# A change to a kernel

A Trainium2 kernel in raw Bass. Each change is traced through the code before it is run; then its result is given, and at the end why.

## The inputs

From the reference program:

~~~python
kernel_name = 'mk_macaron_d4_jaxref_r8_e13a2c'
~~~

The reference program's inputs, by name, type and shape:

~~~text
L0_attn_X: float32 [4, 512, 128]
L0_attn_Wq: float32 [128, 1024]
L0_attn_Wk: float32 [128, 1024]
L0_attn_Wv: float32 [128, 1024]
L0_attn_Wpost: float32 [1024, 128]
L0_ffn_gate_w: float32 [8, 128]
L0_ffn_w1: float32 [8, 128, 512]
L0_ffn_b1: float32 [8, 512]
L0_ffn_w2: float32 [8, 512, 128]
L0_ffn_b2: float32 [8, 128]
L1_attn_ln_g: float32 [128]
L1_attn_ln_b: float32 [128]
L1_attn_w_qkv: float32 [128, 384]
L1_attn_b_qkv: float32 [384]
L1_attn_w_rel: float32 [8, 16]
L1_attn_w_out: float32 [128, 128]
L1_attn_b_out: float32 [128]
L1_ffn_wqkv: float32 [2, 128, 1536]
L1_ffn_q_scale: float32 [2, 64]
L1_ffn_k_scale: float32 [2, 64]
L1_ffn_wo: float32 [2, 512, 128]
L1_ffn_ln_g: float32 [2, 128]
L1_ffn_ln_b: float32 [2, 128]
L1_ffn_w1: float32 [2, 128, 682]
L1_ffn_b1: float32 [2, 682]
L1_ffn_w2: float32 [2, 341, 128]
L1_ffn_b2: float32 [2, 128]
L2_attn_log_dt: float32 [128]
L2_attn_log_A_real: float32 [128, 32]
L2_attn_A_imag: float32 [128, 32]
L2_attn_C_real: float32 [128, 32]
L2_attn_C_imag: float32 [128, 32]
L2_attn_W: float32 [128, 128]
L2_attn_b: float32 [128]
L2_ffn_W_in: float32 [128, 128]
L2_ffn_in_norm_w: float32 [128]
L2_ffn_Wr: float32 [8, 128]
L2_ffn_expert_bias: float32 [8]
L2_ffn_Wg: float32 [8, 512, 128]
L2_ffn_Wu: float32 [8, 512, 128]
L2_ffn_Wd: float32 [8, 128, 512]
L2_ffn_enorm_w: float32 [8, 128]
L2_ffn_out_norm_w: float32 [128]
L2_ffn_W_out: float32 [128, 128]
L3_attn_WQ: float32 [16, 8, 128]
L3_attn_WK: float32 [16, 8, 128]
L3_attn_WV: float32 [16, 8, 128]
L3_attn_WO: float32 [16, 128, 8]
L3_ffn_gate_w: float32 [32, 128]
L3_ffn_w_gate_up: float32 [32, 128, 128]
L3_ffn_w_down: float32 [32, 64, 128]
L3_ffn_shared_w_gate_up: float32 [128, 128]
L3_ffn_shared_w_down: float32 [64, 128]
~~~

## The kernel

This version passes the check below. Parts that the changes do not touch are left out, as marked.

~~~python
import math
import numpy as np
import concourse.bass as bass
from concourse import mybir
from contextlib import ExitStack
F32 = mybir.dt.float32
ALU = mybir.AluOpType
ACT = mybir.ActivationFunctionType
X_AXIS = mybir.AxisListType.X
P = 128
BATCH, SEQ, DIM = 4, 512, 128
TOKENS = BATCH * SEQ
# ... lines 13 to 16 left out
LN_EPS = 1e-5
# ... lines 18 to 47 left out
class Program:
    def __init__(self, nc, ctx, ins, out, scratch):
# ... lines 50 to 52 left out
        self.xn = ctx.enter_context(nc.sbuf_tensor("xn", [P, TILES, DIM], F32))
# ... lines 54 to 61 left out
        self.arena = Arena(ctx.enter_context(nc.sbuf_tensor("arena", [P, floats], F32)), floats)
        self.ps = ctx.enter_context(nc.psum_tensor("ps", [P, 8, 512], F32))
        self.sems, self.blocks = {}, 0
    def sem(self, name):
        if name not in self.sems:
            self.sems[name] = self.ctx.enter_context(self.nc.semaphore(name))
        return self.sems[name]
def bc(ap, n):
    return ap.unsqueeze(2).broadcast_to([ap.shape[0], ap.shape[1], n])
def hold(k, eng, name, value):
    eng.wait_ge(k.sem(name), value)
    eng.sem_inc(k.sem("holds"), 1)
# ... lines 74 to 82 left out
def norm_dve(k, v, n, src, dst, eps=LN_EPS, center=True):
    v.drain()
    for t in range(TILES):
        v.bn_stats(k.stats[:, t, :], src[:, t, :])
    v.drain()
    for t in range(TILES):
        v.bn_aggr(k.moments[:, t, :], k.stats[:, t, :])
    v.drain()
    if not center:
        mean_square(k, v)
    v.tensor_scalar(k.ln_a[:, :], k.moments[:, :, 1], eps, None, ALU.add).then_inc(k.sem("ln_var"), 1)
    v.wait_ge(k.sem("ln_sd"), n + 1)
    v.reciprocal(k.ln_b[:, :], k.ln_b[:, :])
    v.drain()
    for t in range(TILES):
        if center:
            o = v.tensor_scalar(dst[:, t, :], src[:, t, :], k.moments[:, t, 0:1], k.ln_b[:, t:t + 1],
                                ALU.subtract, ALU.mult)
        else:
            o = v.tensor_scalar(dst[:, t, :], src[:, t, :], k.ln_b[:, t:t + 1], None, ALU.mult)
        if t % TPG == TPG - 1:
            o.then_inc(k.sem("ln_done"), 1)
# ... lines 105 to 107 left out
def transpose_pe(k, pe, src, ln=None):
# ... lines 109 to 214 left out
def relu_moe_pe(k, pe, m, n, ln):
    b = relu_moe_layout(k)
    transpose_pe(k, pe, k.xn, ln)
# ... lines 218 to 269 left out
def relu_moe_dve(k, v, m, n, ln):
    b = relu_moe_layout(k)
    norm_dve(k, v, ln, k.x[:, :, :], k.xn[:, :, :])
# ... lines 273 to 402 left out
def attention_pe(k, pe, m, n, ln, c):
# ... lines 404 to 411 left out
    transpose_pe(k, pe, k.xn, ln + (1 if c.bias else 0))
# ... lines 413 to 577 left out
def attention_dve(k, v, m, n, ln, c):
    b = attention_layout(k, c)
    head0, wb = k.att_calls[m] * HEAD_RUNS, k.att_blocks[m]
    norm_dve(k, v, ln, k.x[:, :, :], k.xn[:, :, :])
    if c.bias:
        norm_dve(k, v, ln + 1, k.xn[:, :, :], k.xn[:, :, :])
# ... lines 584 to 600 left out
    def maximum(head, step):
# ... lines 602 to 605 left out
        if c.bias:
# ... lines 607 to 614 left out
            if j == KTILES - 1:
                v.drain()
                v.sem_inc(k.sem("toeplitz_used"), 1)
# ... lines 618 to 659 left out
    if c.bias:
        v.sem_inc(k.sem("toeplitz_used"), c.hold)
    attention_loops(v, c, head0, first_block, begin, iteration)
    if c.blocks > 1:
        v.tensor_tensor(k.x[:, :, :], k.x[:, :, :], k.xn[:, :, :], ALU.add)
# ... lines 665 to 767 left out
def swiglu_pe(k, pe, m, n, ln):
    b = swiglu_layout(k)
    xt = k.xt_calls[m]
    transpose_pe(k, pe, k.xn, ln)
# ... lines 772 to 854 left out
def swiglu_dve(k, v, m, n, ln):
    b = swiglu_layout(k)
    norm_dve(k, v, ln, k.x[:, :, :], k.xn[:, :, :])
# ... lines 858 to 860 left out
    norm_dve(k, v, ln + 1, b["h"], b["h"], F32_EPS, center=False)
# ... lines 862 to 942 left out
    norm_dve(k, v, ln + 2, b["acc"], b["acc"], F32_EPS, center=False)
# ... lines 944 to 1005 left out
def small_pe(k, pe, m, n, ln):
    b = small_layout(k)
    xt = k.xt_calls[m]
    transpose_pe(k, pe, k.xn, ln)
# ... lines 1010 to 1065 left out
def small_dve(k, v, m, n, ln):
    b = small_layout(k)
    norm_dve(k, v, ln, k.x[:, :, :], k.xn[:, :, :])
# ... lines 1069 to 1104 left out
    def body(unit, units, i=None):
        at = (n * UNITS + unit) * GROUPS
        v.wait_ge(k.sem("moe3_down"), at)
        for step in range(units * GROUPS):
# ... lines 1109 to 1118 left out
            if units == 1:
                v.sem_inc(k.sem("moe3_hidden"), 1)
# ... lines 1121 to 1199 left out
def s4d_pe(k, pe, m, n, ln):
# ... lines 1201 to 1203 left out
    xv = k.xn[:, :, :].rearrange("p (b t) d -> p b t d", t=4)
# ... lines 1205 to 1268 left out
def s4d_dve(k, v, m, n, ln):
    b = s4d_layout(k)
    norm_dve(k, v, ln, k.x[:, :, :], k.xn[:, :, :])
# ... lines 1272 to 1349 left out
    with v.Fori(0, CH4 // CHUNK4) as i:
# ... lines 1351 to 1353 left out
        v.sem_inc(k.sem("s4_staged"), 1)
# ... lines 1355 to 1390 left out
    halves = [par[:, :, :CH4], par[:, :, CH4:]]
    a["s4_par"] = c(_np.concatenate([halves[0], halves[0], halves[1], halves[1]], axis=0))
    a["s4_steps"] = _np.concatenate([_np.arange(RSTEP), RSTEP * _np.arange(QSTEPS)]).astype(f)
    turns = _np.repeat(_np.array([[0.25, 0.25, 0.5], [0.0, 0.5, 0.75]]), N2, axis=0)
    a["s4_shifts"] = c(_np.tile(_np.concatenate([turns, turns * TWO_PI], axis=1), (2, 1)).astype(f))
    steps, freq = _np.arange(SEQ), _np.arange(SEQ)
    angle = ((2 * freq[None, :] + 1) * steps[:, None] % (4 * SEQ)) * (TWO_PI / (4 * SEQ))
    both = _np.concatenate([_np.cos(angle), -_np.sin(angle)], axis=1)
    a["dft_forward"] = c(both.reshape(4, P, 2 * SEQ).transpose(1, 0, 2).astype(f))
    a["dft_back"] = c((both.T / SEQ).reshape(8, P, SEQ).transpose(1, 0, 2).astype(f))
    a["s4_w"], a["s4_bias"] = c(i["L2_attn_W"].T), i["L2_attn_b"]
HEADSL, HDL, WINDOW = 8, 64, 64
INNER = HEADSL * HDL
PAIRS = HEADSL // 2
LAYERS = 2
QK_SCALE = 8.0
HID = int(DIM * 4 * 2 / 3)
CH = -(-HID // P)
SEEN = WINDOW + P
HALVES = 2 * TPG
def local_layout(k):
    a = k.arena
    a.reset()
    b = {}
    b["y"] = a.take(TILES, P)
    b["wqkv"] = a.take(3, INNER)
    b["wo"] = a.take(PAIRS, P)
    b["w1"] = a.take(2, CH, P)
    b["w2"] = a.take(CH, P)
    b["vec"] = a.take(2 + 2 * CH)
    b["scales"] = a.take(2, HDL)
    b["b2"] = a.take(P)
    b["mask"] = a.take(2, 2, SEEN)
    b["half"] = a.take(2)
    b["cos"], b["sin"] = a.take(TPG, 2, HDL), a.take(TPG, 2, HDL)
    b["tc"], b["ts"] = a.take(TPG, 2, HDL), a.take(TPG, 2, HDL)
    b["qT"] = a.take(PAIRS, TOKENS)
    b["kT"] = a.take(PAIRS, P + TOKENS)
    b["v"] = a.take(1 + TILES, INNER)
    b["early"] = a.take(2, PAIRS, P)
    temp = a.at
    b["hs"] = a.take(TPG, P)
    b["qk"] = a.take(TPG, 2 * INNER)
    b["qsq"] = a.take(2, 2 * INNER)
    b["norms"] = a.take(2, 2 * HEADSL)
    b["swp"] = a.take(2, 2 * INNER)
    b["qr"] = a.take(2, 2 * INNER)
    a.reset(temp)
    b["qm"] = a.take(2, HEADSL, P)
    b["s"] = a.take(2, 4, SEEN)
    b["p"] = a.take(2, 4, SEEN)
    b["pT"] = a.take(2, 6, P)
    b["negmax"] = a.take(2, 4)
    b["sum"] = a.take(2, HEADSL)
    b["o"] = a.take(2, INNER)
    b["oT"] = a.take(2, INNER)
    a.reset(temp)
    b["ge"] = a.take(2, GROUP)
    b["hid"] = a.take(2, CH, GROUP)
    return b
def local_sync(k, sp, m, n, ln):
    b = local_layout(k)
    sp.wait_ge(k.sem("x_updated"), m + 1)
    once = k.sem("lf_tables")
    sp.dma_start(b["mask"], k.ins["lf_mask"]).then_inc(once, 16)
    sp.dma_start(b["half"], k.ins["a0_mask"]).then_inc(once, 16)
    sp.dma_start(b["cos"], k.ins["lf_cos"]).then_inc(once, 16)
    sp.dma_start(b["sin"], k.ins["lf_sin"]).then_inc(once, 16)
    low, high = slice(0, DIM // 2), slice(DIM // 2, DIM)
    for layer in range(LAYERS):
        ll = n * LAYERS + layer
        w, w_ffn = k.sem("lf_weights"), k.sem("lf_ffn_weights")
        if layer:
            sp.wait_ge(k.sem("lf_layer_done"), ll)
        sp.dma_start(b["wqkv"], k.ins["lf_wqkv"][layer, :, :]).then_inc(w, 16)
        sp.dma_start(b["scales"], k.ins["lf_scales"][layer, :].partition_broadcast(P)).then_inc(w, 16)
        sp.dma_start(b["wo"], k.ins["lf_wo"][layer, :, :]).then_inc(w_ffn, 16)
        sp.dma_start(b["w1"], k.ins["lf_w1"][layer, :, :]).then_inc(w_ffn, 16)
        sp.dma_start(b["w2"], k.ins["lf_w2"][layer, :, :]).then_inc(w_ffn, 16)
        sp.dma_start(b["vec"], k.ins["lf_vec"][layer, :, :]).then_inc(w_ffn, 16)
        sp.dma_start(b["b2"], k.ins["lf_b2"][layer, :].partition_broadcast(P)).then_inc(w_ffn, 16)
        for part in range(2):
            if part:
                with sp.Fori(0, TILES // 2) as i:
                    for s in range(2):
                        hold(k, sp, "lf_squared", ll * TILES + i * 2 + (s + LEAD))
                        hold(k, sp, "lf_values", 2 * ll * TILES + i * 4 + (2 * s - 2 + LEAD))
                        src = b["v"].rearrange("p t d -> p (t d)")[WINDOW:P, bass.ds(i * (2 * INNER) + s * INNER, INNER)]
                        sp.dma_start(b["early"][0:WINDOW, s, :, 0:HDL],
                                     src.rearrange("p (a h d) -> p a h d", h=2, d=HDL)[:, :, 0, :])\
                            .then_inc(k.sem(f"lf_early{s}"), 16)
            sp.wait_ge(k.sem("lf_y_ready"), 2 * ll + part + 1)
            moved = k.sem("lf_shifted")
            sp.dma_start(k.xn[1:P, :, high], b["y"][0:P - 1, :, high]).then_inc(moved, 16)
            for bt in range(BATCH):
                t = bt * TPG
                sp.dma_start(k.xn[0:1, t + 1:t + TPG, high], b["y"][P - 1:P, t:t + TPG - 1, high]).then_inc(moved, 16)
def sequences(eng, sequence):
    with eng.Fori(0, BATCH - 1) as bt:
        sequence(bt, False)
    sequence(BATCH - 1, True)
SHIFTS = 16 * (1 + BATCH)
def local_pe(k, pe, m, n, ln):
    b = local_layout(k)
    for layer in range(LAYERS):
        ll = n * LAYERS + layer
        pe.wait_ge(k.sem("lf_halves_joined"), 2 * ll + 1)
        pe.wait_ge(k.sem("lf_shifted"), SHIFTS * (2 * ll + 1))
        transpose_pe(k, pe, k.xn)
        pe.wait_ge(k.sem("xT_ready"), (k.xt_calls[m] + 2 * layer + 1) * GROUPS)
        pe.wait_ge(k.sem("lf_weights"), 32 * (ll + 1))
        def project(tile, t):
            pe.wait_ge(k.sem("lf_staged"), tile + (t + 1))
            pe.wait_ge(k.sem("lf_squared"), tile + (t - 1 + LEAD))
            for part in range(3):
                o = pe.matmul(k.ps[:, 3 * (t % 2) + part, :], b["hs"][:, t % TPG, :], b["wqkv"][:, part, :],
                              start=True, stop=True)
            o.then_inc(k.sem("lf_projected"), 1)
        def sequence(bt, last):
            tile = ll * TILES + bt * TPG
            for t in range(TPG):
                if t + 3 < TPG or not last:
                    project(tile, t + 3)
                pe.wait_ge(k.sem("lf_rotated"), tile + (t + 1 + LEAD))
                pe.wait_ge(k.sem("lf_keys"), tile + (t + LEAD))
                for c in range(2 * PAIRS):
                    for part in ("qr", "swp"):
                        o = pe.matmul(k.ps[:, 6 + c // PAIRS, c % PAIRS * P:(c % PAIRS + 1) * P],
                                      b[part][:, t % 2, c * P:(c + 1) * P], k.ident[:, :],
                                      start=(part == "qr"), stop=(part == "swp"))
                o.then_inc(k.sem("lf_turned"), 1)
        for t in range(3):
            project(ll * TILES, t)
        sequences(pe, sequence)
        pe.wait_ge(k.sem("lf_keys"), LEAD + (ll + 1) * TILES)
        pe.wait_ge(k.sem("lf_ffn_weights"), 80 * (ll + 1))
        def scores(bt, u):
            at, tile, t = ll * BATCH * HALVES + bt * HALVES, ll * TILES + bt * TPG, u // 2
            if u % 2 == 0:
                pe.wait_ge(k.sem("lf_queries_masked"), tile + (t + 1))
            if u >= 2:
                pe.wait_ge(k.sem("lf_maxima"), at + (u - 1))
            for h in range(4):
                head = 4 * (u % 2) + h
                for to, key, keys in (((0, P, P), (P, P - WINDOW, WINDOW)) if h % 2 == 0 else ((SEEN, P - WINDOW, SEEN),)):
                    o = pe.matmul(k.ps[:, 2 * (u % 2) + h // 2, to:to + keys], b["qm"][:, t % 2, head, :],
                                  b["kT"].rearrange("p a c -> p (a c)")
                                  [:, bass.ds(bt * SEQ + (head // 2 * (P + TOKENS) + t * P + key), keys)],
                                  start=True, stop=True)
            o.then_inc(k.sem("lf_scores"), 1)
        def sequence(bt, last):
            at, tile = ll * BATCH * HALVES + bt * HALVES, ll * TILES + bt * TPG
            def turn(u):
                pe.wait_ge(k.sem("lf_probs"), at + (u + 1 + LEAD))
                pe.wait_ge(k.sem("lf_probs_copied_act"), at + (u + LEAD))
                pe.wait_ge(k.sem("lf_probs_copied_dve"), at + (u + LEAD))
                for pair in range(2):
                    heads = b["p"][:, u % 2, 2 * pair:2 * pair + 2, :].rearrange("p h c -> p (h c)")
                    for c, first in enumerate((P, 0, 2 * SEEN - P)):
                        o = pe.transpose(k.ps[:, 4 + pair, c * P:(c + 1) * P], heads[:, first:first + P], k.ident[:, :])
                o.then_inc(k.sem("lf_probs_turned"), 1)
            def values(u):
                t = u // 2
                pe.wait_ge(k.sem("lf_probs_copied_act"), at + (u + 1 + LEAD))
                pe.wait_ge(k.sem("lf_probs_copied_dve"), at + (u + 1 + LEAD))
                if u % 2 == 0:
# ... lines 1557 to 1596 left out
        transpose_pe(k, pe, k.xn, ln + 1 + layer)
        pe.wait_ge(k.sem("xT_ready"), (k.xt_calls[m] + 2 * layer + 2) * GROUPS)
# ... lines 1599 to 1622 left out
def local_act(k, a, m, n, ln):
    b = local_layout(k)
    norm_act(k, a, ln)
    for layer in range(LAYERS):
        ll = n * LAYERS + layer
        transpose_act(k, a, k.xt_calls[m] + 2 * layer, k.xT)
        if layer == 0:
            a.wait_ge(k.sem("lf_cleared"), n + 1)
        use_table(k, a, ACT.Sqrt)
        def keep(bt, tile, t):
            a.wait_ge(k.sem("lf_projected"), tile + (t + 1 + LEAD))
            a.wait_ge(k.sem("lf_rotated"), tile + (t - 3 + LEAD if t > 1 else LEAD))
            qk = k.ps[:, 3 * (t % 2):3 * (t % 2) + 2, :]
            if t > 1:
                a.wait_ge(k.sem("lf_summed"), tile + (t - 1))
            a.activation(b["qsq"][:, t % 2, :].rearrange("p (a b) -> p a b", a=2), qk, ACT.Square)
            a.activation(b["qk"][:, t % TPG, :].rearrange("p (a b) -> p a b", a=2), qk, ACT.Copy)
            a.activation(b["v"].rearrange("p t d -> p (t d)")[:, bass.ds(bt * (TPG * INNER) + (t + 1) * INNER, INNER)],
                         k.ps[:, 3 * (t % 2) + 2, :], ACT.Copy).then_inc(k.sem("lf_squared"), 1)
        def lengths(tile, t):
            a.wait_ge(k.sem("lf_summed"), tile + (t + 1))
            a.activation(b["norms"][:, t % 2, :], b["norms"][:, t % 2, :], ACT.Sqrt).then_inc(k.sem("lf_lengths"), 1)
        def sequence(bt, last):
            tile = ll * TILES + bt * TPG
            for t in range(TPG):
                if t + 2 < TPG or not last:
                    keep(bt, tile, t + 2)
                if t + 1 < TPG or not last:
                    lengths(tile, t + 1)
                a.wait_ge(k.sem("lf_turned"), tile + (t + 1 + LEAD))
                for half, (dst, first) in enumerate((("qT", 0), ("kT", P))):
                    o = a.activation(b[dst][:, :, bass.ds(bt * SEQ + (t * P + first), P)],
                                     k.ps[:, 6 + half, :].rearrange("p (a b) -> p a b", a=PAIRS), ACT.Copy)
                o.then_inc(k.sem("lf_keys"), 1)
        keep(0, ll * TILES, 0)
        keep(0, ll * TILES, 1)
        lengths(ll * TILES, 0)
        sequences(a, sequence)
        a.wait_ge(k.sem("lf_rotated"), LEAD + (ll + 1) * TILES)
        use_table(k, a, ACT.Exp)
        def exps(bt, u):
            at, tile, t = ll * BATCH * HALVES + bt * HALVES, ll * TILES + bt * TPG, u // 2
            a.wait_ge(k.sem("lf_maxima"), at + (u + 1))
            if u % 2 == 0:
                a.wait_ge(k.sem("lf_out"), tile + (t - 1 + LEAD))
            if u > 1:
                a.wait_ge(k.sem("lf_probs_turned"), at + (u - 1))
            for h in range(4):
                o = a.activation(b["p"][:, u % 2, h, :], b["s"][:, u % 2, h, :], ACT.Exp, scale=-1.0,
                                 bias=b["negmax"][:, u % 2, h:h + 1],
                                 accum_out=b["sum"][:, t % 2, 4 * (u % 2) + h:4 * (u % 2) + h + 1])
            o.then_inc(k.sem("lf_probs"), 1)
        def sequence(bt, last):
            at, tile = ll * BATCH * HALVES + bt * HALVES, ll * TILES + bt * TPG
            def out_copy(t):
                a.wait_ge(k.sem("lf_out_turned"), tile + (t + 1))
                a.wait_ge(k.sem("lf_out_projected"), tile + (t - 1 + LEAD))
                a.activation(b["oT"][:, t % 2, :], k.ps[:, 7, :], ACT.Copy).then_inc(k.sem("lf_out_copied"), 1)
            for u in range(HALVES):
                if u + 1 < HALVES or not last:
                    exps(bt, u + 1)
                a.wait_ge(k.sem("lf_probs_turned"), at + (u + 1))
                a.wait_ge(k.sem("lf_values"), at + (u - 1 + LEAD))
                a.activation(b["pT"][:, u % 2, 0:3, :], k.ps[:, 4, 0:3 * P].rearrange("p (a b) -> p a b", a=3), ACT.Copy)\
                    .then_inc(k.sem("lf_probs_copied_act"), 1)
                if u % 2 == 0 and u:
                    out_copy(u // 2 - 1)
            out_copy(TPG - 1)
        exps(0, 0)
        sequences(a, sequence)
        a.wait_ge(k.sem("lf_added"), LEAD + (ll + 1) * TILES)
        norm_act(k, a, ln + 1 + layer)
        transpose_act(k, a, k.xt_calls[m] + 2 * layer + 1, k.xT, b["vec"][:, 0:1], b["vec"][:, 1:2])
        use_table(k, a, ACT.Gelu)
        with a.Fori(0, GROUPS // 2) as i:
            at = ll * GROUPS * CH + i * (2 * CH)
            a.wait_ge(k.sem("lf_hidden"), at + LEAD)
            for step in range(2 * CH):
                c = step % CH
                a.wait_ge(k.sem("lf_up"), at + (step + 1))
                if step >= 2:
                    a.wait_ge(k.sem("lf_hidden"), at + (step - 1 + LEAD))
                a.activation(b["ge"][:, step % 2, :], k.ps[:, 2 * (step % 2) + 1, :], ACT.Gelu,
                             bias=b["vec"][:, 2 + CH + c:3 + CH + c]).then_inc(k.sem("lf_gelu"), 1)
# ... lines 1707 to 1726 stand in the diff
        for half in range(2):
            own, other = (slice(half * 32, half * 32 + 32), slice((1 - half) * 32, (1 - half) * 32 + 32))
            v.tensor_tensor(b["ts"][:, :, :, own], b["sin"][:, :, :, own],
                            b["scales"][:, :, other].unsqueeze(1).broadcast_to([P, TPG, 2, 32]), ALU.mult)
        v.wait_ge(k.sem("xT_ready"), (k.xt_calls[m] + 2 * layer + 1) * GROUPS)
        v.drain()
        def stage(bt, tile, t):
            v.wait_ge(k.sem("lf_projected"), tile + (t - 3 + LEAD if t > 1 else LEAD))
            v.tensor_copy(b["hs"][:, t % TPG, :], k.xT[:, bass.ds(bt * SEQ + t * P, P)]).then_inc(k.sem("lf_staged"), 1)
        def add_squares(tile, t):
            v.wait_ge(k.sem("lf_squared"), tile + (t + 1 + LEAD))
            v.tensor_reduce(b["norms"][:, t % 2, :], b["qsq"][:, t % 2, :].rearrange("p (h d) -> p h d", d=HDL), X_AXIS,
                            ALU.add).then_inc(k.sem("lf_summed"), 1)
        def rotate(tile, t):
            norms = b["norms"][:, t % 2, :]
            v.wait_ge(k.sem("lf_lengths"), tile + (t + 1))
            v.tensor_scalar(norms, norms, 1e-12, None, ALU.max)
            v.drain()
            v.reciprocal(norms, norms)
            v.drain()
            qk = b["qk"][:, t, :].rearrange("p (h d) -> p h d", d=HDL)
            v.tensor_tensor(qk, qk, bc(norms, HDL), ALU.mult)
            v.drain()
            qk, turned, swapped = (x.rearrange("p (a h d) -> p a h d", a=2, d=HDL)
                                   for x in (b["qk"][:, t, :], b["qr"][:, t % 2, :], b["swp"][:, t % 2, :]))
            v.wait_ge(k.sem("lf_turned"), tile + (t - 1 + LEAD))
            for half in range(2):
                own, other = (slice(half * 32, half * 32 + 32), slice((1 - half) * 32, (1 - half) * 32 + 32))
                v.tensor_tensor(swapped[:, :, :, own], qk[:, :, :, other],
                                b["ts"][:, t, :, own].unsqueeze(2).broadcast_to([P, 2, HEADSL, 32]), ALU.mult)
            v.tensor_tensor(turned, qk, b["tc"][:, t, :, :].unsqueeze(2).broadcast_to([P, 2, HEADSL, HDL]), ALU.mult)
            v.drain()
            v.sem_inc(k.sem("lf_rotated"), 1)
        def sequence(bt, last):
            tile = ll * TILES + bt * TPG
            for t in range(TPG):
                if t + 1 < TPG or not last:
                    add_squares(tile, t + 1)
                if not last:
                    stage(bt, tile, t + TPG)
                rotate(tile, t)
        for t in range(TPG):
            stage(0, ll * TILES, t)
        add_squares(ll * TILES, 0)
        sequences(v, sequence)
        v.wait_ge(k.sem("lf_keys"), LEAD + (ll + 1) * TILES)
        def queries(bt, t):
            for half in range(2):
                o = v.tensor_scalar(b["qm"][:, t % 2, :, :].rearrange("p (a h) c -> p a h c", h=2)[:, :, half, :],
                                    b["qT"][:, :, bass.ds(bt * SEQ + t * P, P)], b["half"][:, half:half + 1],
                                    QK_SCALE * math.sqrt(HDL), ALU.mult, ALU.mult)
            o.then_inc(k.sem("lf_queries_masked"), 1)
        def early(bt, t):
            src = b["v"].rearrange("p t d -> p (t d)")[WINDOW:P, bass.ds(bt * (TPG * INNER) + t * INNER, INNER)]
            v.tensor_copy(b["early"][WINDOW:P, t % 2, :, HDL:P], src.rearrange("p (a h d) -> p a h d", h=2, d=HDL)[:, :, 1, :])\
                .then_inc(k.sem("lf_early"), 1)
        def maxima(bt, u):
            at = ll * BATCH * HALVES + bt * HALVES
            v.wait_ge(k.sem("lf_probs"), at + (u - 1 + LEAD))
            hold(k, v, "lf_scores", at + (u + 1 + LEAD))
            for h in range(4):
                o = v.tensor_tensor_reduce(b["s"][:, u % 2, h, :],
                                           k.ps[:, 2 * (u % 2) + h // 2, h % 2 * SEEN:(h % 2 + 1) * SEEN],
                                           b["mask"][:, min(u % HALVES // 2, 1), h % 2, :], -1.0, 3.0e38, ALU.add, ALU.min,
                                           b["negmax"][:, u % 2, h:h + 1])
            o.then_inc(k.sem("lf_maxima"), 1)
        def sequence(bt, last):
            at, tile = ll * BATCH * HALVES + bt * HALVES, ll * TILES + bt * TPG
            def copy(u):
                v.wait_ge(k.sem("lf_values"), at + (u - 1 + LEAD))
                v.wait_ge(k.sem("lf_probs_turned"), at + (u + 1))
                v.tensor_copy(b["pT"][:, u % 2, 3:6, :], k.ps[:, 5, 0:3 * P].rearrange("p (a b) -> p a b", a=3))\
                    .then_inc(k.sem("lf_probs_copied_dve"), 1)
            def out(t):
                v.wait_ge(k.sem("lf_values"), at + (2 * t + 2 + LEAD))
                total = b["sum"][:, t % 2, :]
                v.reciprocal(total, total)
                v.drain()
                v.tensor_tensor(b["o"][:, t % 2, :].rearrange("p (h d) -> p h d", d=HDL),
                                k.ps[:, 6, :].rearrange("p (h d) -> p h d", d=HDL), bc(total, HDL), ALU.mult)\
# ... lines 1807 to 1833 left out
        v.sem_inc(k.sem("lf_y_ready"), 1)
        v.tensor_copy(k.xn[:, :, low], b["y"][:, :, low]).then_inc(k.sem("lf_halves_joined"), 1)
        v.wait_ge(k.sem("lf_ffn_weights"), 80 * (ll + 1))
        v.wait_ge(k.sem("lf_shifted"), SHIFTS * (2 * ll + 2))
        norm_dve(k, v, ln + 1 + layer, k.xn[:, :, :], k.xn[:, :, :])
# ... lines 1839 to 1857 left out
        if layer + 1 < LAYERS:
            v.memset(k.xn[0:1, 0:TILES:TPG, DIM // 2:DIM], 0.0)
            v.drain()
            v.sem_inc(k.sem("lf_y_ready"), 1)
            v.sem_inc(k.sem("lf_layer_done"), 1)
        else:
# ... lines 1864 to 1866 left out
            v.sem_inc(k.sem("lf_layer_done"), 1)
            v.sem_inc(k.sem("x_updated"), 1)
# ... lines 1869 to 1921 left out
def build(nc, ins, out, stages=STAGES):
    scratch = nc.dram_tensor("gates_dram", (32 * TILES, P), F32, kind="Internal").ap()
    with ExitStack() as ctx:
# ... lines 1925 to 1950 left out
        def run(which, eng):
            for name in LED.get(which, []):
                eng.sem_inc(k.sem(name), LEAD)
# ... lines 1954 to 2002 left out
~~~

## The check

Each version is built for the chip and then run in the instruction-level simulator with its race detector on. The run must end, and the outputs must be finite and agree with the reference within bounds. A version can fail by a data race, a semaphore race, a deadlock, NaN or inf, wrong values, a read of memory that it has not written, or a refusal by the build. The simulator fills memory that was never written with NaN and refuses most reads of bytes that still belong to an earlier tile.

## Change 1, to the kernel above

~~~diff
--- before.py
+++ after.py
@@ -1707,20 +1707,19 @@
 def local_dve(k, v, m, n, ln):
     b = local_layout(k)
     low = slice(0, DIM // 2)
-    norm_dve(k, v, ln, k.x[:, :, :], k.xn[:, :, :])
-    v.drain()
-    v.tensor_copy(b["y"], k.xn[:, :, :])
-    v.drain()
+    norm_dve(k, v, ln, k.x[:, :, :], b["y"])
     v.memset(k.xn[0:1, 0:TILES:TPG, DIM // 2:DIM], 0.0)
+    v.drain()
+    v.sem_inc(k.sem("lf_y_ready"), 1)
+    v.tensor_copy(k.xn[:, :, low], b["y"][:, :, low]).then_inc(k.sem("lf_halves_joined"), 1)
     v.memset(b["early"], 0.0)
     v.memset(b["kT"][:, :, 0:P], 0.0)
     v.memset(b["v"][:, 0, :], 0.0).then_inc(k.sem("lf_cleared"), 1)
-    v.drain()
-    v.sem_inc(k.sem("lf_y_ready"), 1)
     v.wait_ge(k.sem("lf_tables"), 64 * (n + 1))
     for layer in range(LAYERS):
         ll = n * LAYERS + layer
-        v.tensor_copy(k.xn[:, :, low], b["y"][:, :, low]).then_inc(k.sem("lf_halves_joined"), 1)
+        if layer:
+            v.tensor_copy(k.xn[:, :, low], b["y"][:, :, low]).then_inc(k.sem("lf_halves_joined"), 1)
         v.wait_ge(k.sem("lf_weights"), 32 * (ll + 1))
         sc = b["scales"].unsqueeze(1)
         v.tensor_tensor(b["tc"], b["cos"], sc.broadcast_to([P, TPG, 2, HDL]), ALU.mult)
~~~

### Trace

1. Hunks, in order.
- `norm_dve` for `ln` now targets `b["y"]` instead of `k.xn`. The `drain`/`tensor_copy(b["y"], k.xn)`/`drain` trio goes.
- After the memset of `k.xn[0:1, 0:TILES:TPG, 64:128]`, a `drain`, `sem_inc(lf_y_ready)` and the low-half copy y→xn with `lf_halves_joined` are inserted.
- The memsets of `early`, `kT[:, :, 0:P]` and `v[:, 0, :]` (`lf_cleared`) now follow those signals. The `drain` and `lf_y_ready` that came after them go.
- The low-half copy at the loop top runs only for layer 1.

2. Is `b["y"]` a legal `norm_dve` destination? `a.take(TILES, P)` is indexed elsewhere as `b["y"][0:P - 1, :, high]`, three dims in SBUF fp32, so `dst[:, t, :]` is a [128,128] slice. The write comes after `v.wait_ge(k.sem("ln_sd"), n + 1)`, which also preceded the old copy into y. This closes.

3. Are the y values landed before they are read? The last `tensor_scalar` of the norm and the xn memset precede `v.drain()`. Then `lf_y_ready` rises and the copy of y low issues. The Trainium skill warns that same-engine read-after-write on the Vector engine needs more than the implicit flush; the explicit `drain` covers it. The shift DMAs read y high after `sp.wait_ge(k.sem("lf_y_ready"), 2 * ll + part + 1)`, value 1 at ll=0.

4. Is all of xn filled before PE transposes it? Low: the copy, with `lf_halves_joined` = 1. High, partitions 1..127: one DMA. High, partition 0: tiles 0,4,8,12 by memset, the rest by four DMAs. PE waits `lf_halves_joined` ≥ 1 and `lf_shifted` ≥ 80. The memset is before the drain. Complete.

5. Do counts hold? `lf_halves_joined`: prologue 1, FFN 2, layer-1 top 3, FFN 4; the PE wait for ll=1 is 3. `lf_y_ready`: prologue 1, FFN 2, end of layer 0 3. Unchanged.

6. Who relied on the removed order "memsets, drain, `lf_y_ready`"? Act writes `kT` and `v` only after `lf_cleared` ≥ n+1 in layer 0, so Act is ordered, as is whatever follows from Act's signals. DVE's own `early` copies come long after drains in `rotate`. That leaves `local_sync`.

7. Trace SP at n=0, layer 0. Part 0: wait `lf_y_ready` ≥ 1, issue five shift DMAs. Part 1: before its own `lf_y_ready` wait it enters `sp.Fori(0, TILES // 2)`. At i=0, s=0 the waits are `lf_squared` ≥ 0 + 0 + 0 + LEAD = LEAD, and `lf_values` ≥ 0 + 0 + (−2 + LEAD) = LEAD−2. Then a DMA reads `b["v"]` partitions 64..127, columns 0..511, which is tile 0, and writes `early[0:64, 0, :, 0:64]`.

8. Do those waits need Act to have run? `run` adds LEAD to the names in `LED`, whose list is not printed. The consumers fix it: `add_squares(tile, 0)` waits for `lf_squared` ≥ LEAD+1 to see the first tile squared, so the count is LEAD before any square. Likewise `out(0)` waits `lf_values` ≥ LEAD+2 for the first two turns, so its base is LEAD. Both SP waits of this first trip are met by the credit alone.

9. So the only thing ordering this DMA after DVE's memsets of `early` (all of it) and `v[:, 0, :]` was `lf_y_ready`, raised after the drain that followed them. Now it rises before both. SP can issue the s=0 DMA while DVE is still doing the xn copy and the `early` memset. `lf_tables`, `lf_weights` and `lf_shifted` are not waited on by SP here. The DMA's write of `early` slot 0 against the memset's write is unordered, and its read of `v` tile 0 against that memset is unordered.

10. Other trips: i=0, s=1 waits `lf_squared` ≥ LEAD+1, which needs Act's first `keep`, after `lf_cleared`; ordered. A middle trip, i=4, s=0, needs LEAD+8, and the last, i=7, s=1, needs LEAD+15; both are ordered. Layer 1 starts from 16+LEAD, long after the memsets. Only the first trip is exposed.

11. Ranking: the race on `early` slot 0 and `v` tile 0 exists on every schedule, as no wait joins the two sides. Stale or unwritten `v` bytes reaching PE would be its consequence and come later. No count blocks anyone. The forecast is a data race between SP's first `early` DMA and the moved DVE memsets.

Verdict before the run: it fails with a data race (chance of passing: 4 in 100).

### Result

The version failed with a data race.

~~~text
RaceCondition: Single-core race (core 0)
READ(arena) without proper synchronization with prior op WRITE(arena) which is DVE instruction #1244, but this READ is only synchronized with DVE instructions through #1240. The current op is SDMA packets on HWDGE queue of SP (qSPDynamicHW) engines 0,1,2,3,4,5,6,7,8,9,10,11,12,13,14,15 (#69 on engine 0).
Prior Instruction I-1682 : DVE Memset out=[dt.float32@arena_set+25226:[[45760, 128], [1, 512]]] mode=Const constant=0  update:S[lf_cleared]++1
Current Instruction I-231 :  SP DMACopy out=[dt.float32@arena_set+33930:[[45760, 64], [128, 4], [1, 64]]] in=[dt.float32@arena_set:R[SP_tmp_229][[45760, 64], [128, 4], [1, 64]]] queue=qSPDynamicHW mode=Copy oob_is_err=True cce_op=AluOpType.bypass single_packet=False ant_dge_precooked=False  update:S[lf_early0]+=16
~~~

## Trying a fix

Step 9 found it: SP DMA I-231 (`lf_early0`) reads `b["v"]` tile 0 while Memset I-1682, DVE #1244, is unordered; synchronization reaches only #1240. A repair needs SP to wait for `lf_cleared`, whose memset also follows that of `early`; this keeps the early `lf_y_ready`.

~~~diff
--- before.py
+++ after.py
@@ -1472,4 +1472,5 @@
         for part in range(2):
             if part:
+                sp.wait_ge(k.sem("lf_cleared"), n + 1)
                 with sp.Fori(0, TILES // 2) as i:
                     for s in range(2):
~~~

The wait orders the first DMA's read of `v` and write of `early` after all three memsets. DVE reaches them without a wait on SP's part 1, so no cycle arises. One increment per call matches `n + 1`, as in `local_act`; layer 1 finds it met, and a later call's increment follows on DVE. The remaining risks are a left-out reader of the cleared regions and whether the last memset's completion covers the `early` memset. Chance of passing: 90 in 100.

The patched version passed the check.

The passing run confirms that the added wait removes the reported race without a deadlock; it was not run on a chip. The patch cures the fault and keeps the early `lf_y_ready`, so the shift DMAs may still overlap the memsets. It gives up only the overlap of those memsets with SP's first `early` copy. The wait is one repair and not the only one: raising `lf_y_ready` after the memsets again would also order the pair, but would take back the early signal. In layer 1 the wait is already met. No run tested the pair on `early` alone.

## Why change 1 failed

Engines synchronise only through semaphores, and unsynchronised access to the same memory is a real hazard, as the Trainium skill's overview says. Before the change, the memsets and a `drain` preceded `lf_y_ready`, which SP awaits ahead of this loop. A chip could copy stale `v` tile 0 into `early` after the `early` memset (not run). A memset of `early` that lands after the copy leaves zeros, which are the values that the cleared `v` tile 0 would have given. Whether a stale copy would change an output rests on the left-out lines that read `early`.

The trace in hindsight. Steps 7 to 9 decided it. Step 7 is false in "columns 0..511": the `[:, :, 0, :]` index makes the DMA read 4 × 64 = 256 of those 512 columns, as the message's `[128, 4], [1, 64]` shows. The other counts (80, LEAD+1, LEAD+8, LEAD+15) recount correctly. Step 8 inferred the LEAD credit without the left-out `LED`; the message agrees with it for this DMA. Step 9's `early` pair stays unnamed by the run. The patched version keeps the other edits and passes, so under the simulator the reordering in steps 2 to 5 holds.

To carry over. When a semaphore increment is moved ahead of initialising writes, list every queue that used it as cover for those writes, and try the first loop trip of any consumer whose own waits are already met by an initial credit.
